# A change to a kernel

A Trainium2 kernel in raw Bass. Each change is traced through the code before it is run; then its result is given, and at the end why.

## The inputs

From the reference program:

~~~python
kernel_name = 'mk_macaron_d1_jaxref_r8_2b5938'
~~~

The reference program's inputs, by name, type and shape:

~~~text
L0_attn_x: float32 [8, 1024, 128]
L0_attn_Wq: float32 [128, 128]
L0_attn_bq: float32 [128]
L0_attn_Wk: float32 [128, 128]
L0_attn_bk: float32 [128]
L0_attn_Wv: float32 [128, 128]
L0_attn_bv: float32 [128]
L0_attn_Wo: float32 [128, 128]
L0_attn_bo: float32 [128]
L0_ffn_W_in: float32 [128, 128]
L0_ffn_in_norm_w: float32 [128]
L0_ffn_Wr: float32 [8, 128]
L0_ffn_expert_bias: float32 [8]
L0_ffn_Wg: float32 [8, 512, 128]
L0_ffn_Wu: float32 [8, 512, 128]
L0_ffn_Wd: float32 [8, 128, 512]
L0_ffn_enorm_w: float32 [8, 128]
L0_ffn_out_norm_w: float32 [128]
L0_ffn_W_out: float32 [128, 128]
~~~

## The kernel

This version passes the check below. Parts that the changes do not touch are left out, as marked.

~~~python
from contextlib import ExitStack
import concourse.bass as bass
import concourse.mybir as mybir
import numpy as np
F32, F32R, BF16, I32 = mybir.dt.float32, mybir.dt.float32r, mybir.dt.bfloat16, mybir.dt.int32
ALU, ACT, AX = mybir.AluOpType, mybir.ActivationFunctionType, mybir.AxisListType
P = 128
BATCH, SEQ = 8, 1024
TILES = BATCH * SEQ // P
FIRST = 2
QUAD = 4
GROUPS = TILES // QUAD
EXPERTS, TOP, FF = 8, 2, 512
CHUNKS = FF // P
SLOT_TILES = TILES * TOP + EXPERTS
HEADS, HD = 16, 8
HV = HD + 1
CHUNK_TILES = SEQ // P
KV = HEADS * HV * HD
LN_EPS = 1e-5
RMS_EPS = float(np.finfo(np.float32).eps)
ROW = P + 4
BACK = 4
OUT_ROWS = TOP * TILES * P
SCATTER_LAG = 7
def wait(engine, semaphore, value):
    if not isinstance(value, int) or value > 0:
        engine.wait_ge(semaphore, value)
def wait_apart(engine, semaphore, value, passed):
    engine.wait_ge(semaphore, value)
    engine.sem_inc(passed, 1)
THIRDS = [(0, 6 * HV * HD), (6 * HV * HD, 11 * HV * HD), (11 * HV * HD, KV)]
def least(a, b):
    return a if not isinstance(a, int) else min(a, b)
def staggered(engine, count, unroll, steps, before=None, back=2):
    most = max(lag for lag, _ in steps)
    depth = -(-(most + back) // unroll) * unroll
    def turn(base, k):
        for lag, fn in steps:
            i = base + k - lag
            if not isinstance(i, int) or 0 <= i < count:
                fn(i, (k - lag) % unroll)
    for t in range(depth):
        if before and t % unroll == 0:
            before(t)
        turn(t - t % unroll, t % unroll)
    with engine.Fori(depth // unroll, count // unroll) as body:
        t = body * unroll
        if before:
            before(t)
        for k in range(unroll):
            turn(t, k)
    for t in range(count, count + most):
        if before and t % unroll == 0:
            before(t)
        turn(t - t % unroll, t % unroll)
def build(nc, d):
    with ExitStack() as ctx:
        def sb(name, shape, dt=F32):
            return ctx.enter_context(nc.sbuf_tensor(name, shape, dt))
        def sem(name):
            return ctx.enter_context(nc.semaphore(name))
        x = sb("x", [P, TILES, P])
        w_in, w_out, wo = sb("w_in", [P, P]), sb("w_out", [P, P]), sb("w_o", [P, P])
# ... lines 65 to 74 left out
        ones = sb("ones", [P, P])
        head_mask = sb("head_mask", [P, HEADS * HV])
        iota_col = sb("iota_col", [P, SLOT_TILES])
        iota_bf = sb("iota_bf", [P, SLOT_TILES], BF16)
# ... lines 79 to 126 left out
        phi = sb("phi", [P, 4, 2 * P])
        v_one = sb("v_one", [P, 4, HEADS * HV])
        kv = sb("kv", [P, 2, KV])
        bqkv, bias_rest = kv[:, 0, 0:3 * P], kv[:, 1, 0:3 * P]
        intra = sb("intra", [P, 2, HEADS * HV])
        q_t = sb("q_t", [P, 4, P])
        state = sb("state", [P, 4, HEADS * HV])
        recip_den = sb("recip_den", [P, 2, HEADS])
        att = sb("att", [P, 2, P])
        att_t = sb("att_t", [P, 2, P])
        psum = ctx.enter_context(nc.psum_tensor("psum", [P, 8, 512], F32))
        h_dram = nc.dram_tensor("h_dram", [TILES * P, P], F32, kind="Internal").ap()
        out_dram = nc.dram_tensor("out_dram", [OUT_ROWS + SLOT_TILES * P, ROW], F32, kind="Internal").ap()
# ... lines 140 to 164 left out
        sums_done, read_done, reduced, q_turned, q_t_ready = sem("sums_done"), sem("read_done"), sem("reduced"), sem("q_turned"), sem("q_t_ready")
        state_done, state_ready, inter_done, total_done = sem("state_done"), sem("state_ready"), sem("inter_done"), sem("total_done")
        den_done, att_ready, att_turned, att_t_ready, o_done, att_added = (
            sem("den_done"), sem("att_ready"), sem("att_turned"), sem("att_t_ready"), sem("o_done"), sem("att_added"))
        ones_set, parts_made = sem("ones_set"), sem("parts_made")
        block = ctx.enter_context(nc.Block())
        def end_stage(engine, stage):
            engine.drain().then_inc(stage_done, 1)
            engine.wait_ge(stage_done, 5 * stage)
        SMALL_LOADS = [(w_in, "w_in"), (w_out, "w_out"), (wo, "wo"), (wr, "wr"), (wqkv, "wqkv"),
# ... lines 175 to 178 left out
        ROW_LOADS = [(enorm, "enorm"), (rbias, "rbias"), (bo, "bo")]
        N_LOADS = len(SMALL_LOADS) + len(ROW_LOADS) + 1
        @block.sync
        def _(sp):
# ... lines 183 to 192 left out
            def ffn(layer, stage):
                off = layer * GROUPS
                def store_h(i, u):
                    sp.wait_ge(h_scaled, off + i + 1)
                    sp.dma_start(h_dram[bass.ds(i * (QUAD * P), QUAD * P), :].rearrange("(k p) m -> p k m", p=P),
                                 h[:, u, :, :]).then_inc(h_stored[u], 16)
                staggered(sp, GROUPS, 2, [(0, store_h)])
                for p in range(2):
                    sp.wait_ge(h_stored[p], 8 * (off + GROUPS))
                end_stage(sp, stage)
                end_stage(sp, stage + 1)
                end_stage(sp, stage + 2)
                def load_back(i, u):
                    wait(sp, mixed, off + i - 3)
                    for w in range(TOP):
                        rows = out_dram[bass.ds((i * QUAD + w * TILES) * P, QUAD * P), :]
                        sp.dma_start(back[:, u, w, :, :], rows.rearrange("(k p) m -> p k m", p=P)
                                     ).then_inc(back_loaded[u], 16)
                def store_x(i, u):
                    sp.wait_ge(x_added, off + i + 1)
                    sp.dma_start(out_tok[:, bass.ds(i * QUAD, QUAD), :], x[:, bass.ds(i * QUAD, QUAD), :]).then_inc(x_stored, 16)
                if layer == 0:
                    staggered(sp, GROUPS, BACK, [(0, load_back)], back=4)
                else:
                    staggered(sp, GROUPS, BACK, [(0, load_back), (5, store_x)], back=4)
                end_stage(sp, stage + 3)
            ffn(0, 2)
# ... lines 220 to 223 left out
        def _(pe):
            end_stage(pe, 1)
            def ffn(layer, stage):
                off = layer * GROUPS
                def turn_ln(i, u):
                    pe.wait_ge(normed, off + i + 1)
                    wait(pe, ln_t_ready, off + i - 1)
                    for k in range(QUAD):
                        last = pe.transpose(psum[:, u, k * P:(k + 1) * P], ln[:, u, k, :], ident[:, :])
                    last.then_inc(ln_turned, 1)
                def product_in(i, u):
                    pe.wait_ge(ln_t_ready, off + i + 1)
                    wait(pe, h_scaled, off + i - 1)
                    for k in range(QUAD):
                        last = pe.matmul(psum[:, 2 + u, k * P:(k + 1) * P], ln_t[:, u, k * P:(k + 1) * P], w_in[:, :],
                                         start=True, stop=True)
                    last.then_inc(h_product, 1)
                def turn_h(i, u):
                    pe.wait_ge(h_scaled, off + i + 1)
                    wait(pe, h_t_ready, off + i - 1)
                    for k in range(QUAD):
                        last = pe.transpose(psum[:, 4 + u, k * P:(k + 1) * P], h[:, u, k, :], ident[:, :])
                    last.then_inc(h_turned, 1)
                def router(i, u):
                    pe.wait_ge(h_t_ready, off + i + 1)
                    wait(pe, logits_kept, off + i - 1)
                    for k in range(QUAD):
                        last = pe.matmul(psum[:, 6 + u, k * EXPERTS:(k + 1) * EXPERTS], h_t[:, u, k * P:(k + 1) * P],
                                         wr[:, :], start=True, stop=True)
                    last.then_inc(logits_done, 1)
                staggered(pe, GROUPS, 2, [(3, product_in), (2, turn_ln), (5, turn_h), (6, router)])
                end_stage(pe, stage)
                pe.wait_ge(route_pe, layer * 2 + 1)
                pe.matmul(psum[:, 0, 0:EXPERTS], before_here[:, :], picks_here[:, :], start=True, stop=True)
                pe.matmul(psum[:, 1, 0:EXPERTS], ones[:, :], picks_here[:, :], start=True, stop=True).then_inc(route_act, 1)
                def place(i, u):
                    pe.wait_ge(hot_ready, layer * TOP * TILES + i + 1)
                    pe.matmul(psum[:, 2, 0:SLOT_TILES], hot_place[:, u, :], hot_row[:, u, :],
                              start=False, stop=False, skip_group_check=True).then_inc(hot_used, 1)
                pe.wait_ge(route_pe, layer * 2 + 2)
                pe.matmul(psum[:, 2, 0:SLOT_TILES], hot_place[:, 0, :], hot_row[:, 0, :],
                          start=True, stop=False, skip_group_check=True).then_inc(route_act, 1)
                staggered(pe, TOP * TILES, 4, [(0, place)])
                end_stage(pe, stage + 1)
                pe.wait_ge(experts_loaded, 48)
# ... lines 269 to 271 left out
                def read_experts(t):
                    pe.load(registers, tile_expert[0:1, bass.ds(t + 1, 4)])
                    for k in range(4):
                        weights_at[k] = pe.snap(registers[k], min_val=0, max_val=(EXPERTS - 1) * P)
                def turn_slots(i, u):
                    pe.wait_ge(gathered[u], 4 * (experts_off + i) - 4 * u + 16)
                    wait(pe, slot_ht_ready, experts_off + i - 1)
                    pe.transpose(psum[:, 7 * (u % 2), 0:P], slot_h[:, u, :], ident[:, :]).then_inc(slot_turned, 1)
                def gate_and_up(i, u):
                    pe.wait_ge(slot_ht_ready, experts_off + i + 1)
                    wait(pe, act_done, experts_off + i - 1)
                    pe.wait_ge(gate_fetched, experts_off + i + 1)
                    pe.wait_ge(up_fetched, experts_off + i + 1)
                    for c in range(CHUNKS):
                        pe.matmul(psum[:, 1 + u % 2, c * P:(c + 1) * P], gate_now[:, u % 2, c * P:(c + 1) * P],
                                  slot_ht[:, u % 2, :], start=True, stop=True)
                    for c in range(CHUNKS):
                        last = pe.matmul(psum[:, 3 + u % 2, c * P:(c + 1) * P], up_now[:, u % 2, c * P:(c + 1) * P],
                                         slot_ht[:, u % 2, :], start=True, stop=True)
                    last.then_inc(gate_up, 1)
                def down(i, u):
                    pe.wait_ge(act_done, experts_off + i + 1)
                    wait(pe, slot_ready, experts_off + i - 1)
                    at = weights_at[(u + 2) % 4]
                    for c in range(CHUNKS):
                        last = pe.matmul(psum[:, 5 + u % 2, 0:P], act_t[:, u % 2, c * P:(c + 1) * P], wd[:, bass.ds(at * CHUNKS + c * P, P)],
                                         start=(c == 0), stop=(c == CHUNKS - 1))
                    last.then_inc(down_done, 1)
                staggered(pe, SLOT_TILES, 4, [(0, turn_slots), (1, gate_and_up), (2, down)], before=read_experts)
                end_stage(pe, stage + 2)
                def turn_mix(i, u):
                    pe.wait_ge(mix_scaled, off + i + 1)
                    wait(pe, mix_t_ready, off + i - 1)
                    for k in range(QUAD):
                        last = pe.transpose(psum[:, u, k * P:(k + 1) * P], h[:, u, k, :], ident[:, :])
                    last.then_inc(mix_turned, 1)
                def product_out(i, u):
                    pe.wait_ge(mix_t_ready, off + i + 1)
                    wait(pe, x_added, off + i - 1)
                    for k in range(QUAD):
                        last = pe.matmul(psum[:, 2 + u, k * P:(k + 1) * P], h_t[:, u, k * P:(k + 1) * P], w_out[:, :],
                                         start=True, stop=True)
                    last.then_inc(y_done, 1)
                staggered(pe, GROUPS, 2, [(5, product_out), (4, turn_mix)])
                end_stage(pe, stage + 3)
            def attention():
                def turn_ln(i, u):
                    if u % QUAD == 0:
                        q = u // QUAD
                        pe.wait_ge(a_normed, i + QUAD)
                        wait(pe, a_ln_t, i)
                        wait(pe, att_added, i - 11)
                        for k in range(QUAD):
                            last = pe.transpose(psum[:, 0, k * P:(k + 1) * P], ln[:, q, k, :], ident[:, :])
                        last.then_inc(a_turned, QUAD)
                def product_qkv(i, u):
                    q, k = u // QUAD, u % QUAD
                    pe.wait_ge(a_ln_t, i - k + QUAD)
                    wait(pe, a_exps, i)
                    pe.matmul(psum[:, 1, 0:3 * P], ln_t[:, q, k * P:(k + 1) * P], wqkv[:, :], start=True, stop=False)
                    pe.matmul(psum[:, 1, 0:3 * P], part_ones[0:65, :], bias_parts[0:65, :], start=False, stop=True).then_inc(qkv_done, 1)
                def turn_q(i, u):
                    pe.wait_ge(phi_ready, i + 1)
                    wait(pe, q_t_ready, i)
                    wait(pe, att_t_ready, i - 4)
                    pe.transpose(psum[:, 6, 0:P], phi[:, u % 4, 0:P], ident[:, :]).then_inc(q_turned, 1)
                def add_state(i, u):
                    wait(pe, state_ready, i)
                    pe.wait_ge(phi_ready, i + 1)
                    pe.matmul(psum[:, 5, 0:HEADS * HV], phi[:, u % 4, P:2 * P], v_one[:, u % 4, :],
                              start=(u == 0), stop=(u == CHUNK_TILES - 1), skip_group_check=True).then_inc(state_done, 1)
                def sums(i, u):
                    pe.wait_ge(kv_ready, i + 1)
                    for n, (a, b) in enumerate(THIRDS):
                        wait(pe, read_done, 3 * i + n - 2)
                        pe.matmul(psum[:, 2 + n, 0:b - a], upto_here[:, :], kv[:, u % 2, a:b], start=True, stop=True).then_inc(sums_done, 1)
                def read_state(i, u):
                    pe.wait_ge(q_t_ready, i + 1)
                    wait(pe, state_ready, i)
                    wait(pe, total_done, i)
                    pe.matmul(psum[:, 7, 0:HEADS * HV], q_t[:, u % 4, :], state[:, (u + 3) % 4, :], start=True, stop=True).then_inc(inter_done, 1)
                def turn_att(i, u):
                    pe.wait_ge(att_ready, i + 1)
                    wait(pe, att_t_ready, i)
                    wait(pe, q_t_ready, least(i + 5, TILES))
                    pe.transpose(psum[:, 6, 0:P], att[:, u % 2, :], ident[:, :]).then_inc(att_turned, 1)
                def product_o(i, u):
                    pe.wait_ge(att_t_ready, i + 1)
                    wait(pe, att_added, i)
                    wait(pe, a_ln_t, least(i + 15 - (u + 3) % QUAD, TILES))
                    pe.matmul(psum[:, 0, 0:P], att_t[:, u % 2, :], wo[:, :], start=True, stop=True).then_inc(o_done, 1)
                staggered(pe, TILES, CHUNK_TILES, [(13, turn_att), (8, turn_q), (3, turn_ln), (8, add_state), (8, sums),
                                                   (4, product_qkv), (11, read_state), (14, product_o)])
                end_stage(pe, 6)
            ffn(0, 2)
            attention()
            ffn(1, 7)
        @block.scalar
        def _(act_e):
            end_stage(act_e, 1)
            def ffn(layer, stage):
                off = layer * GROUPS
                def root_variance(i, u):
                    act_e.wait_ge(stats_done, off + i + 1)
                    wait(act_e, normed, off + i - 1)
                    act_e.activation(std[:, u, :], mean_var[:, u, :, 1], ACT.Sqrt, bias=eps_ln[:, 0:1]).then_inc(std_ready, 1)
                def keep_ln_t(i, u):
                    act_e.wait_ge(ln_turned, off + i + 1)
                    wait(act_e, h_product, off + i - 1)
                    act_e.activation(ln_t[:, u, :], psum[:, u, :], ACT.Copy).then_inc(ln_t_ready, 1)
                def square_h(i, u):
                    act_e.wait_ge(h_product, off + i + 1)
                    wait(act_e, h_scaled, off + i - 1)
                    for k in range(QUAD):
                        last = act_e.activation(squares[:, u, k, :], psum[:, 2 + u, k * P:(k + 1) * P], ACT.Square,
                                                accum_out=sumsq[:, u, k:k + 1])
                    last.then_inc(sumsq_done, 1)
                    act_e.wait_ge(sumsq_done, off + i + 1)
                    act_e.activation(rms[:, u, :], sumsq[:, u, :], ACT.Sqrt, scale=1.0 / P, bias=eps_rms[:, 0:1]).then_inc(rms_ready, 1)
                def keep_h_t(i, u):
                    act_e.wait_ge(h_turned, off + i + 1)
                    wait(act_e, logits_done, off + i - 1)
                    act_e.activation(h_t[:, u, :], psum[:, 4 + u, :], ACT.Copy, scale=in_norm[:, 0:1]).then_inc(h_t_ready, 1)
                staggered(act_e, GROUPS, 2, [(3, square_h), (2, keep_ln_t), (5, keep_h_t), (0, root_variance)])
                end_stage(act_e, stage)
                act_e.wait_ge(route_exp, 2 * layer + 1)
                act_e.activation(gates[:, :, :], scratch[:, :, :], ACT.Exp).then_inc(route_exp, 1)
                end_stage(act_e, stage + 1)
                n0 = layer * SLOT_TILES
                registers = [act_e.alloc_register(f"act_expert_{layer}_{k}") for k in range(4)]
                weights_at = {}
                def read_experts(t):
                    act_e.load(registers, tile_expert[0:1, bass.ds(t + 3, 4)])
                    for k in range(4):
                        weights_at[k] = act_e.snap(registers[k], min_val=0, max_val=(EXPERTS - 1) * P)
                def fetch_up(i, u):
                    if layer == 0 and isinstance(i, int) and i == 0:
                        act_e.wait_ge(experts_loaded, 48)
                    wait(act_e, gate_up, n0 + i - 1)
                    act_e.activation(up_now[:, u % 2, :], wu[:, bass.ds(weights_at[u] * CHUNKS, FF)], ACT.Copy).then_inc(up_fetched, 1)
                def keep_slot_ht(i, u):
                    act_e.wait_ge(slot_turned, n0 + i + 1)
                    wait(act_e, gate_up, n0 + i - 1)
                    act_e.activation(slot_ht[:, u % 2, :], psum[:, 7 * (u % 2), 0:P], ACT.Copy, scale=in_norm[:, 0:1]).then_inc(slot_ht_ready, 1)
                def silu_gate(i, u):
                    act_e.wait_ge(gate_up, n0 + i + 1)
                    wait(act_e, act_done, n0 + i - 1)
                    act_e.activation(silu[:, u % 2, :], psum[:, 1 + u % 2, :], ACT.Silu).then_inc(silu_done, 1)
                def square_slots(i, u):
                    act_e.wait_ge(down_done, n0 + i + 1)
                    wait(act_e, scattered[u], 4 * (n0 + i) - 4 * u)
                    act_e.activation(slot_sq[:, u, :], psum[:, 5 + u % 2, 0:P], ACT.Square,
                                     accum_out=slot_out[:, u, P:P + 1]).then_inc(slot_sumsq, 1)
                staggered(act_e, SLOT_TILES, 4, [(0, keep_slot_ht), (0, fetch_up), (1, silu_gate), (2, square_slots)],
                          before=read_experts, back=4)
                end_stage(act_e, stage + 2)
                def root_back(i, u):
                    act_e.wait_ge(back_loaded[u], 8 * (off + i + BACK) - 8 * u)
                    wait(act_e, mixed, off + i - 1)
                    act_e.activation(back_rms[:, u % 2, :, :], back[:, u, :, :, P], ACT.Sqrt, scale=1.0 / P,
                                     bias=eps_rms[:, 0:1]).then_inc(back_rms_ready, 1)
                def square_mix(i, u):
                    act_e.wait_ge(mixed, off + i + 1)
                    wait(act_e, mix_rrms, off + i - 1)
                    for k in range(QUAD):
                        last = act_e.activation(squares[:, u % 2, k, :], ln[:, u % 2, k, :], ACT.Square,
                                                accum_out=sumsq[:, u % 2, k:k + 1])
                    last.then_inc(mix_sumsq, 1)
                    act_e.wait_ge(mix_sumsq, off + i + 1)
                    act_e.activation(rms[:, u % 2, :], sumsq[:, u % 2, :], ACT.Sqrt, scale=1.0 / P, bias=eps_rms[:, 0:1]).then_inc(mix_rms_ready, 1)
                def keep_mix_t(i, u):
                    act_e.wait_ge(mix_turned, off + i + 1)
                    wait(act_e, y_done, off + i - 1)
                    act_e.activation(h_t[:, u % 2, :], psum[:, u % 2, :], ACT.Copy, scale=out_norm[:, 0:1]).then_inc(mix_t_ready, 1)
                staggered(act_e, GROUPS, BACK, [(2, square_mix), (0, root_back), (4, keep_mix_t)])
                end_stage(act_e, stage + 3)
            def attention():
                def root_variance(i, u):
                    if u % QUAD == 0:
                        q = u // QUAD
                        act_e.wait_ge(a_stats, i + QUAD)
                        wait(act_e, a_rstd, i - QUAD)
                        act_e.activation(std[:, q, :], mean_var[:, q, :, 1], ACT.Sqrt, bias=eps_ln[:, 0:1]).then_inc(a_std, QUAD)
                def keep_ln_t(i, u):
                    if u % QUAD == 0:
                        q = u // QUAD
                        act_e.wait_ge(a_turned, i + QUAD)
                        wait(act_e, qkv_done, i - QUAD)
                        act_e.activation(ln_t[:, q, :], psum[:, 0, :], ACT.Copy).then_inc(a_ln_t, QUAD)
                def normalise(i, u):
                    if u % QUAD == 0:
                        q = u // QUAD
                        act_e.wait_ge(a_shift, i + QUAD)
                        wait(act_e, a_turned, i - QUAD)
                        for k in range(QUAD):
                            last = act_e.activation(ln[:, q, k, :], x[:, bass.ds(i + k, 1), :].rearrange("p a m -> p (a m)"),
                                                    ACT.Identity, scale=rstd[:, q, k:k + 1], bias=shift[:, q, k:k + 1])
                        last.then_inc(a_normed, QUAD)
                def elu_parts(i, u):
                    act_e.wait_ge(qkv_done, i + 1)
                    wait(act_e, phi_ready, i - 1)
                    act_e.activation(exps[:, u % 2, :], psum[:, 1, 0:2 * P], ACT.Exp)
                    act_e.activation(relus[:, u % 2, :], psum[:, 1, 0:2 * P], ACT.Relu)
                    wait(act_e, state_done, i - 3)
                    wait(act_e, kv_ready, i - 3)
                    act_e.activation(v_one[:, u % 4, :].rearrange("p (h e) -> p h e", h=HEADS)[:, :, 0:HD],
                                     psum[:, 1, 2 * P:3 * P].rearrange("p (h d) -> p h d", h=HEADS), ACT.Copy).then_inc(a_exps, 1)
                def keep_q_t(i, u):
                    act_e.wait_ge(q_turned, i + 1)
                    wait(act_e, inter_done, i - 3)
                    act_e.activation(q_t[:, u % 4, :], psum[:, 6, 0:P], ACT.Copy).then_inc(q_t_ready, 1)
                def keep_att_t(i, u):
                    act_e.wait_ge(att_turned, i + 1)
                    wait(act_e, o_done, i - 1)
                    act_e.activation(att_t[:, u % 2, :], psum[:, 6, 0:P], ACT.Copy).then_inc(att_t_ready, 1)
                staggered(act_e, TILES, CHUNK_TILES, [(13, keep_att_t), (5, elu_parts), (8, keep_q_t), (3, keep_ln_t),
                                                      (1, root_variance), (2, normalise)])
                end_stage(act_e, 6)
# ... lines 490 to 492 left out
        @block.gpsimd
        def _(pool):
            pool.memset(slot_out[:, :, :], 0.0)
            end_stage(pool, 1)
            def ffn(layer, stage):
                end_stage(pool, stage)
                end_stage(pool, stage + 1)
                n0 = layer * SLOT_TILES
                def gather(i, u):
                    wait(pool, slot_turned, n0 + i - 3)
                    pool.tensor_copy(gather_now[:, u:u + 1], gather_row[:, bass.ds(i, 1)]).then_inc(gather_indexed, 1)
                    wait_apart(pool, gather_indexed, n0 + i + 1, passed)
                    pool.indirect_dma_start(out=slot_h[:, u, :], out_offset=None, in_=h_dram[:, :],
                                            in_offset=bass.IndirectOffsetOnAxis(ap=gather_now[:, u:u + 1], axis=0)
                                            ).then_inc(gathered[u], 16)
                def scatter(i, u):
                    pool.wait_ge(slot_ready, n0 + i + 1)
                    pool.tensor_copy(scatter_now[:, u:u + 1], scatter_row[:, bass.ds(i, 1)]).then_inc(scatter_indexed, 1)
                    wait_apart(pool, scatter_indexed, n0 + i + 1, passed)
                    pool.indirect_dma_start(out=out_dram[:, :],
                                            out_offset=bass.IndirectOffsetOnAxis(ap=scatter_now[:, u:u + 1], axis=0),
                                            in_=slot_out[:, u, :], in_offset=None).then_inc(scattered[u], 16)
                staggered(pool, SLOT_TILES, 4, [(0, gather), (SCATTER_LAG, scatter)])
                for u in range(4):
                    pool.wait_ge(scattered[u], 4 * (n0 + SLOT_TILES))
                end_stage(pool, stage + 2)
                end_stage(pool, stage + 3)
            def attention():
                def products(i, u):
                    pool.wait_ge(phi_ready, i + 1)
                    wait(pool, sums_done, 3 * i - 3)
                    k = phi[:, u % 4, P:2 * P].rearrange("p (h d) -> p h d", h=HEADS)
                    v = v_one[:, u % 4, :].rearrange("p (h e) -> p h e", h=HEADS)
                    pool.tensor_tensor(kv[:, u % 2, :].rearrange("p (h e d) -> p h e d", h=HEADS, e=HV),
                                       k.unsqueeze(2).broadcast_to([P, HEADS, HV, HD]),
                                       v.unsqueeze(3).broadcast_to([P, HEADS, HV, HD]), ALU.mult).then_inc(kv_ready, 1)
                def add_bo(i, u):
                    pool.wait_ge(a_normed, i + 1)
                    xt = x[:, bass.ds(i, 1), :].rearrange("p a m -> p (a m)")
                    pool.tensor_tensor(xt, xt, bo[:, :], ALU.add).then_inc(bo_added, 1)
                def halve(i, u):
                    pool.wait_ge(read_done, 3 * i + 3)
                    pairs = read[:, u % 2, :].rearrange("p (n d) -> p n d", d=HD)
                    pool.tensor_tensor(pairs[:, :, 0:HD // 2], pairs[:, :, 0:HD // 2], pairs[:, :, HD // 2:HD], ALU.add).then_inc(halved, 1)
                staggered(pool, TILES, CHUNK_TILES, [(7, products), (10, halve), (7, add_bo)])
                end_stage(pool, 6)
            ffn(0, 2)
            attention()
            ffn(1, 7)
        @block.vector
        def _(dve):
            step = [0]
            dve.memset(ones[:, :], 1.0)
            dve.memset(v_one[:, :, :], 1.0)
            dve.memset(state[:, :, :], 0.0)
            dve.memset(tile_expert[:, :], 0)
            dve.memset(eps_ln[:, :], LN_EPS)
            dve.memset(eps_rms[:, :], RMS_EPS).then_inc(ones_set, 1)
            dve.wait_ge(loaded, 16 * N_LOADS)
            dve.tensor_copy(iota_bf[:, :], iota_col[:, :])
            made = [0]
            def parts(instruction):
                made[0] += 1
                instruction.then_inc(parts_made, 1)
                dve.wait_ge(parts_made, made[0])
            parts(dve.memset(kv[:, 0, 4 * P:5 * P], 0.0))
            for p in (0, 32, 64):
                last = dve.memset(kv[p:p + 1, 0, 4 * P:5 * P], 1.0)
            parts(last)
            parts(dve.tensor_copy(part_ones[:, :], kv[:, 0, 4 * P:5 * P]))
            parts(dve.tensor_copy(bias_parts[:, :], bqkv))
            parts(dve.tensor_tensor(bias_rest, bqkv, bias_parts[:, :], ALU.subtract))
            parts(dve.tensor_copy(bias_parts[32:64, :], kv[32:64, 1, 0:3 * P]))
            parts(dve.tensor_copy(bias_parts[64:96, :], kv[64:96, 1, 0:3 * P]))
            parts(dve.tensor_tensor(kv[64:96, 1, 0:3 * P], kv[64:96, 1, 0:3 * P], bias_parts[64:96, :], ALU.subtract))
            parts(dve.tensor_copy(bias_parts[64:96, :], kv[64:96, 1, 0:3 * P]))
            end_stage(dve, 1)
            def ffn(layer, stage):
                off = layer * GROUPS
                def statistics(i, u):
                    if layer == 0 and isinstance(i, int) and i in (0, FIRST):
                        dve.wait_ge(first_loaded if i == 0 else rest_loaded, 16)
                    wait(dve, std_ready, off + i - 1)
                    for k in range(QUAD):
                        last = dve.bn_stats(stats[:, u, k, :], x[:, bass.ds(i * QUAD + k, 1), :].rearrange("p a m -> p (a m)"))
                    last.then_inc(bn_done, 1)
                    wait_apart(dve, bn_done, off + i + 1, passed)
                    for k in range(QUAD):
                        last = dve.bn_aggr(mean_var[:, u, k, :], stats[:, u, k, :])
                    last.then_inc(stats_done, 1)
                def normalise(i, u):
                    dve.wait_ge(std_ready, off + i + 1)
                    dve.reciprocal(rstd[:, u, :], std[:, u, :]).then_inc(rstd_done, 1)
                    wait(dve, ln_turned, off + i - 1)
                    dve.wait_ge(rstd_done, off + i + 1)
                    for k in range(QUAD):
                        last = dve.tensor_scalar(ln[:, u, k, :], x[:, bass.ds(i * QUAD + k, 1), :].rearrange("p a m -> p (a m)"),
                                                 mean_var[:, u, k, 0:1], rstd[:, u, k:k + 1], ALU.subtract, ALU.mult)
                    last.then_inc(normed, 1)
                def scale_h(i, u):
                    dve.wait_ge(rms_ready, off + i + 1)
                    dve.reciprocal(rrms[:, u, :], rms[:, u, :]).then_inc(rrms_done, 1)
                    wait(dve, h_turned, off + i - 1)
                    wait(dve, h_stored[u], 8 * (off + i) - 8 * u)
                    dve.wait_ge(rrms_done, off + i + 1)
                    dve.tensor_tensor(h[:, u, :, :], psum[:, 2 + u, :].rearrange("p (k m) -> p k m", m=P),
                                      rrms[:, u, :].unsqueeze(2).broadcast_to([P, QUAD, P]), ALU.mult).then_inc(h_scaled, 1)
                def keep_logits(i, u):
                    dve.wait_ge(logits_done, off + i + 1)
                    dve.tensor_copy(logits[:, bass.ds(i * QUAD, QUAD), :].rearrange("p k e -> p (k e)"),
                                    psum[:, 6 + u, 0:QUAD * EXPERTS]).then_inc(logits_kept, 1)
                staggered(dve, GROUPS, 2, [(4, scale_h), (1, normalise), (0, statistics), (7, keep_logits)])
                end_stage(dve, stage)
                def then(instruction):
                    step[0] += 1
                    instruction.then_inc(route_step, 1)
                    dve.wait_ge(route_step, step[0])
                def over_experts(ap):
                    return ap.unsqueeze(2).broadcast_to([P, TILES, EXPERTS])
                def over_tiles(ap):
                    return ap.unsqueeze(1).broadcast_to([P, TILES, EXPERTS])
                then(dve.tensor_tensor(scratch[:, :, :], logits[:, :, :], over_tiles(rbias[:, :]), ALU.add))
                diagonal = wide[:, 0:TILES * EXPERTS * EXPERTS].rearrange("p (t n) -> p t n", t=TILES)[:, :, 0:EXPERTS * EXPERTS:EXPERTS + 1]
                then(dve.memset(diagonal, 0.0))
# ... lines 617 to 624 left out
                then(last)
                then(dve.tensor_reduce(slot_of[:, :, :], beats[:, :, :, :], AX.X, ALU.add))
                then(dve.tensor_scalar(picked[:, :, :], slot_of[:, :, :], float(TOP) - 0.5, None, ALU.is_lt))
                then(dve.tensor_scalar(scratch[:, :, :], picked[:, :, :], -1.0, 1e30, ALU.add, ALU.mult))
                then(dve.tensor_tensor(scratch[:, :, :], scratch[:, :, :], logits[:, :, :], ALU.add))
                then(dve.tensor_reduce(per_token[:, 0, :], scratch[:, :, :], AX.X, ALU.max))
                dve.tensor_tensor(scratch[:, :, :], scratch[:, :, :], over_experts(per_token[:, 0, :]),
                                  ALU.subtract).then_inc(route_exp, 1)
                dve.tensor_reduce(picks_here[:, :], picked[:, :, :].rearrange("p t e -> p e t"), AX.X, ALU.add).then_inc(route_pe, 1)
                dve.wait_ge(route_exp, 2 * layer + 2)
                then(dve.tensor_reduce(per_token[:, 0, :], gates[:, :, :], AX.X, ALU.add))
                then(dve.reciprocal(per_token[:, 1, :], per_token[:, 0, :]))
                then(dve.tensor_tensor(gates[:, :, :], gates[:, :, :], over_experts(per_token[:, 1, :]), ALU.mult))
# ... lines 638 to 640 left out
                then(dve.tensor_tensor(over, counts[:, :].unsqueeze(2).broadcast_to([P, EXPERTS, TILES]),
                                       row_tmp[:, 0:TILES].unsqueeze(1).broadcast_to([P, EXPERTS, TILES]), ALU.is_gt))
                then(dve.tensor_reduce(tile_count[:, :], over, AX.X, ALU.add))
                then(dve.tensor_tensor_scan(tile_end[:, :], ones[:, 0:EXPERTS], tile_count[:, :], 0.0, ALU.mult, ALU.add))
                then(dve.tensor_tensor(first_slot[:, :], tile_end[:, :], tile_count[:, :], ALU.subtract))
                then(dve.scalar_tensor_tensor(out=first_slot[:, :], in0=first_slot[:, :], scalar=float(P),
                                              in1=psum[:, 0, 0:EXPERTS], op0=ALU.mult, op1=ALU.add))
                for e in range(EXPERTS):
                    last = dve.tensor_tensor_scan(slot_of[:, :, e], ones[:, 0:TILES], picked[:, :, e],
                                                  first_slot[:, e:e + 1], ALU.mult, ALU.add)
                then(last)
                then(dve.tensor_tensor(slot_of[:, :, :], slot_of[:, :, :], picked[:, :, :], ALU.subtract))
                then(dve.tensor_tensor(slot_of[:, :, :], slot_of[:, :, :], picked[:, :, :], ALU.mult))
                then(dve.tensor_reduce(pair_slot[:, 1, :], slot_of[:, :, :], AX.X, ALU.max))
                then(dve.tensor_reduce(per_token[:, 0, :], slot_of[:, :, :], AX.X, ALU.add))
                then(dve.tensor_tensor(pair_slot[:, 0, :], per_token[:, 0, :], pair_slot[:, 1, :], ALU.subtract))
                then(dve.tensor_tensor(scratch[:, :, :], slot_of[:, :, :], over_experts(pair_slot[:, 1, :]), ALU.is_equal))
                then(dve.tensor_tensor(scratch[:, :, :], scratch[:, :, :], gates[:, :, :], ALU.mult))
                then(dve.tensor_reduce(pair_gate[:, 1, :], scratch[:, :, :], AX.X, ALU.add))
                then(dve.tensor_tensor(scratch[:, :, :], gates[:, :, :], scratch[:, :, :], ALU.subtract))
                then(dve.tensor_reduce(pair_gate[:, 0, :], scratch[:, :, :], AX.X, ALU.add))
                then(dve.tensor_copy(pair_int[:, 0, :, :], pair_slot[:, :, :]))
                then(dve.tensor_scalar(pair_int[:, 1, :, :], pair_int[:, 0, :, :], P - 1, None, ALU.bitwise_and))
# ... lines 664 to 666 left out
                then(dve.tensor_tensor(ended, tile_end[:, :].unsqueeze(1).broadcast_to([P, SLOT_TILES, EXPERTS]),
                                       iota_col[:, :].unsqueeze(2).broadcast_to([P, SLOT_TILES, EXPERTS]), ALU.is_le))
                then(dve.tensor_reduce(row_tmp[:, :], ended, AX.X, ALU.add))
                then(dve.tensor_scalar(row_tmp[:, :], row_tmp[:, :], float(EXPERTS - 1), float(P), ALU.min, ALU.mult))
                then(dve.tensor_copy(tile_expert[:, 3:3 + SLOT_TILES], row_tmp[:, :]))
# ... lines 672 to 676 left out
                def one_hots(i, u):
                    wait(dve, hot_used, layer * TOP * TILES + i - 3)
                    dve.tensor_scalar(hot_place[:, u, :], iota_bf[:, 0:P], slots[:, bass.ds(i, 1)], None, ALU.is_equal)
                    dve.tensor_scalar(hot_row[:, u, :], iota_bf[:, :], tiles[:, bass.ds(i, 1)], pair_row[:, bass.ds(i, 1)],
                                      ALU.is_equal, ALU.mult).then_inc(hot_ready, 1)
                staggered(dve, TOP * TILES, 4, [(0, one_hots)], back=4)
                dve.wait_ge(hot_used, (layer + 1) * TOP * TILES)
                then(dve.tensor_scalar(row_of[:, :], psum[:, 2, 0:SLOT_TILES], -1.0, None, ALU.add))
                then(dve.tensor_scalar(row_tmp[:, :], row_of[:, :], 0.0, None, ALU.is_lt))
                then(dve.tensor_tensor(row_tmp[:, :], row_tmp[:, :], spare_row[:, :], ALU.mult))
                then(dve.tensor_tensor(row_tmp[:, :], row_tmp[:, :], row_of[:, :], ALU.add))
                then(dve.tensor_copy(scatter_row[:, :], row_tmp[:, :]))
                then(dve.tensor_scalar(row_tmp[:, :], row_of[:, :], float(TILES * P), -float(TILES * P), ALU.is_ge, ALU.mult))
                then(dve.tensor_tensor(row_tmp[:, :], row_tmp[:, :], row_of[:, :], ALU.add))
                then(dve.tensor_scalar(row_tmp[:, :], row_tmp[:, :], 0.0, None, ALU.max))
                then(dve.tensor_copy(gather_row[:, :], row_tmp[:, :]))
# ... lines 693 to 696 left out
                def read_experts(t):
                    dve.load(registers, tile_expert[0:1, bass.ds(t + 1, 6)])
                    for k in range(6):
                        norm_at[k] = dve.snap(registers[k], min_val=0, max_val=(EXPERTS - 1) * P)
                def fetch_gate(i, u):
                    if layer == 0 and isinstance(i, int) and i == 0:
                        dve.wait_ge(experts_loaded, 48)
                    wait(dve, gate_up, n0 + i - 1)
                    dve.tensor_copy(gate_now[:, u % 2, :], wg[:, bass.ds(norm_at[u + 2] * CHUNKS, FF)]).then_inc(gate_fetched, 1)
                def times_up(i, u):
                    dve.wait_ge(silu_done, n0 + i + 1)
                    wait(dve, down_done, n0 + i - 1)
                    dve.tensor_tensor(act_t[:, u % 2, :], silu[:, u % 2, :], psum[:, 3 + u % 2, :], ALU.mult).then_inc(act_done, 1)
                def scale_slots(i, u):
                    dve.wait_ge(slot_sumsq, n0 + i + 1)
                    at = norm_at[(u + 2) % 4]
                    dve.tensor_tensor(slot_out[:, u, 0:P], psum[:, 5 + u % 2, 0:P], enorm[:, bass.ds(at, P)], ALU.mult).then_inc(slot_ready, 1)
                staggered(dve, SLOT_TILES, 4, [(0, fetch_gate), (1, times_up), (2, scale_slots)], before=read_experts)
                end_stage(dve, stage + 2)
                def mix(i, u):
# ... lines 717 to 727 left out
                    for k in range(QUAD):
                        last = dve.scalar_tensor_tensor(out=ln[:, u % 2, k, :], in0=back[:, u, 1, k, 0:P],
                                                        scalar=back_scale[:, u % 2, 1, k:k + 1], in1=scaled_lo[:, u % 2, k, :],
                                                        op0=ALU.mult, op1=ALU.add)
                    last.then_inc(mixed, 1)
                def scale_mix(i, u):
                    dve.wait_ge(mix_rms_ready, off + i + 1)
                    dve.reciprocal(rrms[:, u % 2, :], rms[:, u % 2, :]).then_inc(mix_rrms, 1)
                    wait(dve, mix_turned, off + i - 1)
                    dve.wait_ge(mix_rrms, off + i + 1)
                    dve.tensor_tensor(h[:, u % 2, :, :], ln[:, u % 2, :, :],
                                      rrms[:, u % 2, :].unsqueeze(2).broadcast_to([P, QUAD, P]), ALU.mult).then_inc(mix_scaled, 1)
                def add_x(i, u):
                    dve.wait_ge(y_done, off + i + 1)
                    xs = x[:, bass.ds(i * QUAD, QUAD), :].rearrange("p k m -> p (k m)")
                    dve.scalar_tensor_tensor(out=xs, in0=psum[:, 2 + u % 2, :], scalar=0.5, in1=xs, op0=ALU.mult,
                                             op1=ALU.add).then_inc(x_added, 1)
                staggered(dve, GROUPS, BACK, [(6, add_x), (3, scale_mix), (1, mix)])
                end_stage(dve, stage + 3)
            def attention():
                def statistics(i, u):
                    if u % QUAD == 0:
                        q = u // QUAD
                        wait(dve, a_std, i - QUAD)
                        for k in range(QUAD):
                            last = dve.bn_stats(stats[:, q, k, :], x[:, bass.ds(i + k, 1), :].rearrange("p a m -> p (a m)"))
                        last.then_inc(a_bn, QUAD)
                        wait_apart(dve, a_bn, i + QUAD, passed)
                        for k in range(QUAD):
                            last = dve.bn_aggr(mean_var[:, q, k, :], stats[:, q, k, :])
                        last.then_inc(a_stats, QUAD)
                def reciprocals(i, u):
                    if u % QUAD == 0:
                        q = u // QUAD
                        dve.wait_ge(a_std, i + QUAD)
                        wait(dve, a_normed, i - QUAD)
                        dve.reciprocal(rstd[:, q, :], std[:, q, :]).then_inc(a_rstd, QUAD)
                        dve.wait_ge(a_rstd, i + QUAD)
                        dve.scalar_tensor_tensor(out=shift[:, q, :], in0=mean_var[:, q, :, 0], scalar=-1.0, in1=rstd[:, q, :],
                                                 op0=ALU.mult, op1=ALU.mult).then_inc(a_shift, QUAD)
                def make_phi(i, u):
                    dve.wait_ge(a_exps, i + 1)
                    wait(dve, state_done, i - 3)
                    wait(dve, kv_ready, i - 3)
                    dve.scalar_tensor_tensor(out=phi[:, u % 4, :], in0=exps[:, u % 2, :], scalar=1.0, in1=relus[:, u % 2, :],
                                             op0=ALU.min, op1=ALU.add).then_inc(phi_ready, 1)
                def keep_state(i, u):
                    dve.wait_ge(state_done, i + 1)
                    wait(dve, inter_done, i - 2)
                    if u == CHUNK_TILES - 1:
                        dve.memset(state[:, u % 4, :], 0.0).then_inc(state_ready, 1)
                        return
                    dve.tensor_tensor(state[:, u % 4, :], psum[:, 5, 0:HEADS * HV], head_mask[:, :], ALU.mult).then_inc(state_ready, 1)
                def read_sums(i, u):
                    q = phi[:, u % 4, 0:P].rearrange("p (h d) -> p h d", h=HEADS)
                    wait(dve, reduced, i - 1)
                    for n, (a, b) in enumerate(THIRDS):
                        h0, h1 = a // (HV * HD), b // (HV * HD)
                        dve.wait_ge(sums_done, 3 * i + n + 1)
                        dve.tensor_tensor(read[:, u % 2, a:b].rearrange("p (h e d) -> p h e d", e=HV, d=HD),
                                          psum[:, 2 + n, 0:b - a].rearrange("p (h e d) -> p h e d", e=HV, d=HD),
                                          q[:, h0:h1, :].unsqueeze(2).broadcast_to([P, h1 - h0, HV, HD]), ALU.mult).then_inc(read_done, 1)
                def reduce_sums(i, u):
                    dve.wait_ge(halved, i + 1)
                    wait(dve, att_ready, i - 1)
                    dve.tensor_reduce(intra[:, u % 2, :], read[:, u % 2, :].rearrange("p (n d) -> p n d", d=HD)[:, :, 0:HD // 2],
                                      AX.X, ALU.add).then_inc(reduced, 1)
                def divide(i, u):
                    dve.wait_ge(reduced, i + 1)
                    dve.wait_ge(inter_done, i + 1)
                    dve.tensor_tensor(intra[:, u % 2, :], intra[:, u % 2, :], psum[:, 7, 0:HEADS * HV], ALU.add).then_inc(total_done, 1)
                    dve.wait_ge(total_done, i + 1)
                    both = intra[:, u % 2, :].rearrange("p (h e) -> p h e", h=HEADS)
                    dve.reciprocal(recip_den[:, u % 2, :], both[:, :, HD]).then_inc(den_done, 1)
                    dve.wait_ge(den_done, i + 1)
                    wait(dve, att_turned, i - 1)
                    dve.tensor_tensor(att[:, u % 2, :].rearrange("p (h d) -> p h d", h=HEADS), both[:, :, 0:HD],
                                      recip_den[:, u % 2, :].unsqueeze(2).broadcast_to([P, HEADS, HD]), ALU.mult).then_inc(att_ready, 1)
                def add_x(i, u):
                    dve.wait_ge(o_done, i + 1)
                    dve.wait_ge(bo_added, i + 1)
                    xt = x[:, bass.ds(i, 1), :].rearrange("p a m -> p (a m)")
                    dve.tensor_tensor(xt, psum[:, 0, 0:P], xt, ALU.add).then_inc(att_added, 1)
                staggered(dve, TILES, CHUNK_TILES, [(15, add_x), (9, keep_state), (11, reduce_sums), (9, read_sums), (6, make_phi),
                                                    (12, divide), (2, reciprocals), (0, statistics)])
                end_stage(dve, 6)
            ffn(0, 2)
            attention()
            ffn(1, 7)
def kernel(L0_attn_x, L0_attn_Wq, L0_attn_bq, L0_attn_Wk, L0_attn_bk, L0_attn_Wv, L0_attn_bv, L0_attn_Wo, L0_attn_bo,
           L0_ffn_W_in, L0_ffn_in_norm_w, L0_ffn_Wr, L0_ffn_expert_bias, L0_ffn_Wg, L0_ffn_Wu, L0_ffn_Wd,
           L0_ffn_enorm_w, L0_ffn_out_norm_w, L0_ffn_W_out):
    import concourse.bacc as bacc
    from concourse.bass_utils import run_bass_kernel_spmd
    def laid(a):
        return np.ascontiguousarray(a)
    part, col = np.arange(P)[:, None], np.arange(P)[None, :]
    tiles = np.arange(SLOT_TILES)[None, :]
    head = np.arange(HEADS * HV)[None, :] // HV
    arrays = {
        "x": laid(np.reshape(L0_attn_x, (BATCH * SEQ, P))),
        "w_in": laid(np.transpose(L0_ffn_W_in)), "w_out": laid(np.transpose(L0_ffn_W_out)),
        "wo": laid(np.transpose(L0_attn_Wo)), "wr": laid(np.transpose(L0_ffn_Wr)),
        "wqkv": laid(np.concatenate([np.transpose(L0_attn_Wq), np.transpose(L0_attn_Wk), np.transpose(L0_attn_Wv)], 1)),
        "wg": laid(np.transpose(L0_ffn_Wg, (2, 0, 1)).reshape(P, EXPERTS * FF)),
        "wu": laid(np.transpose(L0_ffn_Wu, (2, 0, 1)).reshape(P, EXPERTS * FF)),
        "wd": laid(np.transpose(np.reshape(L0_ffn_Wd, (EXPERTS, P, CHUNKS, P)), (3, 0, 2, 1)).reshape(P, EXPERTS * FF)),
        "in_norm": laid(np.reshape(L0_ffn_in_norm_w, (P, 1))), "out_norm": laid(np.reshape(L0_ffn_out_norm_w, (P, 1))),
        "enorm": laid(np.reshape(L0_ffn_enorm_w, (EXPERTS * P,))), "rbias": laid(L0_ffn_expert_bias),
        "bqkv": laid(np.concatenate([L0_attn_bq, L0_attn_bk, L0_attn_bv])), "bo": laid(L0_attn_bo),
        "ident": laid((part == col).astype(np.float32)),
        "upto_here": laid((part <= col).astype(np.float32)),
        "before_here": laid((part < col).astype(np.float32)),
        "head_mask": laid((part // HD == head).astype(np.float32)),
        "iota_col": laid(np.broadcast_to(tiles, (P, SLOT_TILES)).astype(np.float32)),
        "pair_row": laid((1 + P * np.arange(TOP * TILES)[None, :] + part).astype(np.float32)),
        "spare_row": laid((OUT_ROWS + 1 + P * tiles + part).astype(np.float32)),
    }
    nc = bacc.Bacc("TRN2", target_bir_lowering=False, num_devices=1)
    d = {n: nc.dram_tensor("in_" + n, a.shape, F32, kind="ExternalInput").ap() for n, a in arrays.items()}
    d["out"] = nc.dram_tensor("out_x", (BATCH * SEQ, P), F32, kind="ExternalOutput").ap()
    build(nc, d)
    r = run_bass_kernel_spmd(nc, [{"in_" + n: a for n, a in arrays.items()}], core_ids=[0])
    return r.results[0]["out_x"].reshape(BATCH, SEQ, P)
~~~

## The check

Each version is built for the chip and then run in the instruction-level simulator with its race detector on. The run must end, and the outputs must be finite and agree with the reference within bounds. A version can fail by a data race, a semaphore race, a deadlock, NaN or inf, wrong values, a read of memory that it has not written, or a refusal by the build. The simulator fills memory that was never written with NaN and refuses most reads of bytes that still belong to an earlier tile.

## Change 1, to the kernel above

~~~diff
--- before.py
+++ after.py
@@ -17,6 +17,7 @@
 HV = HD + 1
 CHUNK_TILES = SEQ // P
 KV = HEADS * HV * HD
+HALF = 256
 LN_EPS = 1e-5
 RMS_EPS = float(np.finfo(np.float32).eps)
 ROW = P + 4
@@ -348,8 +349,8 @@
                 def read_state(i, u):
                     pe.wait_ge(q_t_ready, i + 1)
                     wait(pe, state_ready, i)
-                    wait(pe, total_done, i)
-                    pe.matmul(psum[:, 7, 0:HEADS * HV], q_t[:, u % 4, :], state[:, (u + 3) % 4, :], start=True, stop=True).then_inc(inter_done, 1)
+                    wait(pe, total_done, i - 1)
+                    pe.matmul(psum[:, 7, u % 2 * HALF:u % 2 * HALF + HEADS * HV], q_t[:, u % 4, :], state[:, (u + 3) % 4, :], start=True, stop=True).then_inc(inter_done, 1)
                 def turn_att(i, u):
                     pe.wait_ge(att_ready, i + 1)
                     wait(pe, att_t_ready, i)
@@ -360,7 +361,7 @@
                     wait(pe, att_added, i)
                     wait(pe, a_ln_t, least(i + 15 - (u + 3) % QUAD, TILES))
                     pe.matmul(psum[:, 0, 0:P], att_t[:, u % 2, :], wo[:, :], start=True, stop=True).then_inc(o_done, 1)
-                staggered(pe, TILES, CHUNK_TILES, [(13, turn_att), (8, turn_q), (3, turn_ln), (8, add_state), (8, sums),
+                staggered(pe, TILES, CHUNK_TILES, [(13, turn_att), (8, turn_q), (3, turn_ln), (8, sums), (8, add_state),
                                                    (4, product_qkv), (11, read_state), (14, product_o)])
                 end_stage(pe, 6)
             ffn(0, 2)
@@ -534,7 +535,7 @@
                     pool.wait_ge(read_done, 3 * i + 3)
                     pairs = read[:, u % 2, :].rearrange("p (n d) -> p n d", d=HD)
                     pool.tensor_tensor(pairs[:, :, 0:HD // 2], pairs[:, :, 0:HD // 2], pairs[:, :, HD // 2:HD], ALU.add).then_inc(halved, 1)
-                staggered(pool, TILES, CHUNK_TILES, [(7, products), (10, halve), (7, add_bo)])
+                staggered(pool, TILES, CHUNK_TILES, [(10, halve), (7, products), (7, add_bo)])
                 end_stage(pool, 6)
             ffn(0, 2)
             attention()
@@ -795,7 +796,8 @@
                 def divide(i, u):
                     dve.wait_ge(reduced, i + 1)
                     dve.wait_ge(inter_done, i + 1)
-                    dve.tensor_tensor(intra[:, u % 2, :], intra[:, u % 2, :], psum[:, 7, 0:HEADS * HV], ALU.add).then_inc(total_done, 1)
+                    dve.tensor_tensor(intra[:, u % 2, :], intra[:, u % 2, :], psum[:, 7, u % 2 * HALF:u % 2 * HALF + HEADS * HV],
+                                      ALU.add).then_inc(total_done, 1)
                     dve.wait_ge(total_done, i + 1)
                     both = intra[:, u % 2, :].rearrange("p (h e) -> p h e", h=HEADS)
                     dve.reciprocal(recip_den[:, u % 2, :], both[:, :, HD]).then_inc(den_done, 1)
@@ -808,7 +810,7 @@
                     dve.wait_ge(bo_added, i + 1)
                     xt = x[:, bass.ds(i, 1), :].rearrange("p a m -> p (a m)")
                     dve.tensor_tensor(xt, psum[:, 0, 0:P], xt, ALU.add).then_inc(att_added, 1)
-                staggered(dve, TILES, CHUNK_TILES, [(15, add_x), (9, keep_state), (11, reduce_sums), (9, read_sums), (6, make_phi),
+                staggered(dve, TILES, CHUNK_TILES, [(11, reduce_sums), (9, read_sums), (9, keep_state), (6, make_phi), (15, add_x),
                                                     (12, divide), (2, reciprocals), (0, statistics)])
                 end_stage(dve, 6)
             ffn(0, 2)
~~~

### Trace

1. The hunks in order.
- New constant `HALF = 256`.
- PE `read_state`: the wait becomes `total_done` at `i - 1`. The output in PSUM bank 7 moves to columns `u % 2 * HALF` onward, 144 wide.
- PE attention list: `sums` now precedes `add_state`, both at lag 8 (banks 2-4 and bank 5).
- Pool list: `halve` now precedes `products`, with lags unchanged.
- DVE `divide`: reads the same half of bank 7.
- DVE list: the order becomes `reduce_sums`, `read_sums`, `keep_state`, `make_phi`, `add_x`, `divide`, `reciprocals`, `statistics`. No lag changes.

2. Shapes and operands. `HEADS * HV` is 16 * 9 = 144. The halves are columns 0:144 and 256:400, and both lie inside the 512 fp32 columns of bank 7. `u` is a Python integer, and `CHUNK_TILES` is 8, so `u % 2` equals `i % 2` in the peeled turns and in the loop. DVE still has one PSUM input (bank 7) and one SBUF input (`intra`). Every operand is legal.

3. Do writer and reader agree? `read_state(0)` writes 0:144, and `divide(0)` reads it after `inter_done >= 1`. `read_state(1)` writes 256:400, and `divide(1)` reads it after `inter_done >= 2`. The last tile, 63, has u = 7 and uses 256:400. No column is read before it is written.

4. Reuse of one half. `read_state(2)` overwrites 0:144 after `total_done >= 1`, which `divide(0)` gives with its add, the only reader of PSUM in `divide`. `read_state(63)` waits for 62, which is `divide(61)`. Byte by byte, the write after read is closed. Each matmul has `start=True` and `stop=True`, so clearing the written-bits of the whole bank harms no accumulation; the other half keeps its data.

5. Can PE write one half of bank 7 while DVE reads the other? Take i = 20. `read_state(20)` writes 0:144 at PE turn 31 and waits for `total_done >= 19`, which is `divide(18)`. `divide(19)` reads 256:400 at DVE turn 31. The old wait `total_done >= 20` covered `divide(19)`; the new one does not. Another wait earlier on PE might still cover it, so all of them are needed.

6. The main PE waits up to `read_state(20)` in turn 31:
- `turn_att(18)`: `att_ready >= 19`, from `divide(18)`; also `att_t_ready >= 18` and `q_t_ready >= 23`.
- `turn_q(23)`: `phi_ready >= 24`, `q_t_ready >= 23`, `att_t_ready >= 19`. The last comes from `keep_att_t(18)`.
- `turn_ln(28)`: `att_added >= 17`, which is `add_x(16)` at DVE turn 31. That stands before `divide(19)` in the list.
- `sums(23)`: its last third needs `read_done >= 69`, all of `read_sums(22)` at DVE turn 31. This too precedes `divide(19)`.
- `add_state(23)`: `state_ready >= 23`, from `keep_state(22)`, again before `divide(19)`.
- `product_qkv(27)`: `a_exps >= 27`, from `elu_parts(26)`. That needs `phi_ready >= 25`, older than `divide(19)`.
- `read_state(20)`: `q_t_ready >= 21`, `state_ready >= 20`, `total_done >= 19`.
None of these reaches completion of `divide(19)`.

7. Is there an order the other way? `divide(19)` waits for `reduced >= 20` and `inter_done >= 20`, which is `read_state(19)`. It does not wait for `read_state(20)`. The matmul and the DVE read are therefore unordered in both directions. Both touch all 128 partitions of bank 7. The Trainium skill's page "PSUM — Partial Sum Buffer" says that TensorE writing and VectorE reading one bank and quadrant at once is a collision, even at disjoint columns, and that guards must go by bank rather than by address. The two halves are one 2 KiB bank.

8. Is the overlap likely or only formal? After `keep_state(22)` releases PE, PE has `add_state(23)`, two bias and qkv matmuls, then `read_state(20)`. DVE meanwhile has `make_phi(25)`, `add_x(16)` and the add of `divide(19)`. Both streams start from the same release and need a few short instructions, so the two accesses come close on many of the tiles. Exact times cannot be formed from the code.

9. Could the reorders deadlock? At turn t, DVE `reduce_sums(t-11)` needs Pool `halve(t-11)` from Pool turn t-1, which needs `read_sums(t-11)` from DVE turn t-2. `read_sums(t-9)` needs `sums(t-9)` from PE turn t-1. PE `sums(t-8)` needs `read_sums(t-9)` of DVE turn t and `products(t-8)` of Pool turn t-1. `add_state(t-8)` needs `keep_state(t-9)` of DVE turn t, whose own waits go to PE turn t-1. `turn_ln(t-3)` needs `add_x(t-15)` of DVE turn t; the steps now ahead of it need PE turn t-1, ACT turn t-1, Pool turn t-1 or older. `divide(t-12)` needs `read_state(t-12)` of PE turn t-1. There is no cycle.

10. Do the reorders break a buffer reuse? `kv`: `products(i)` waits for `sums_done >= 3i-3`, so `sums(i-2)` is over. `phi`: `make_phi(i)` waits for `state_done` and `kv_ready` at i-3. `turn_q(i-4)` still precedes `add_state(i-4)` on PE, and matmuls complete in program order; `read_sums(i-4)` is one DVE turn earlier and is covered by the wait of `read_sums(i-3)` for `sums(i-3)`, whose last third waits for `read_done >= 3(i-3)`. `read`: `read_sums(i)` waits for `reduced >= i-1`. `intra`: `reduce_sums(i)` waits for `att_ready >= i-1`. `state`: `keep_state(i)` waits for `inter_done >= i-2`, past `read_state(i-3)`. Bank 5: `add_state(i)` waits for `state_ready >= i`. Banks 2-4 keep a wait per third. All of these hold.

11. Are the other printed PSUM banks in attention shared by unordered engines? Bank 0 goes through `a_ln_t` and `att_added`, bank 1 through `a_exps`, bank 6 through `q_t_ready` and `att_t_ready`. Each waits for the previous reader before any new write, at whole-bank grain. Bank 7 is the only one where that discipline is dropped. The left-out part of `mix` belongs to another stage and does not bear on this.

12. Weighing. Values, addresses and progress come out right. The one fault is the missing order between `read_state(i)` and the add in `divide(i-1)`, from i = 1 onward: a conflict on bank 7 between a PE write and a DVE read. The forecast is a race report on that bank. The remaining doubt is that the columns are disjoint, so a detector that compared bytes alone would let the version pass.

Verdict before the run: it fails with a data race (chance of passing: 30 in 100).

### Result

The version failed with a data race.

~~~text
PsumBankConflict: PSUM bank conflict (core 0): PE WRITE(psum) and the earlier DVE READ(psum) both use PSUM bank 7, partitions 0-31, and nothing orders them: the earlier instruction is DVE instruction #1273 and engine PE is only synchronized with DVE instructions through #1271.
Prior Instruction I-7070 : DVE TensorTensor wait:S[inter_done]>=1 out=[dt.float32@intra_set:[[288, 128], [1, 144]]] in=[dt.float32@intra_set:[[288, 128], [1, 144]], dt.float32@psum_set+3584:[[4096, 128], [1, 144]]] op=AluOpType.add  update:S[total_done]++1
Current Instruction I-1337 :  PE Matmult wait:S[state_ready]>=1 out=[dt.float32@psum_set+3840:[[4096, 128], [1, 144]]] in=[dt.float32@state_set:[[576, 128], [1, 144]], dt.float32@q_t_set+128:[[512, 128], [1, 128]]] start_tensor_calc=True stop_tensor_calc=True tile_size=(128, 128) tile_position=(0, 0)  update:S[inter_done]++1
~~~

## Why change 1 failed

Another version passed the same check. Against the failing version (the hunks that bear on the fault; 3 others are left out):

~~~diff
--- before.py
+++ after.py
@@ -349,8 +348,8 @@
                 def read_state(i, u):
                     pe.wait_ge(q_t_ready, i + 1)
                     wait(pe, state_ready, i)
-                    wait(pe, total_done, i - 1)
-                    pe.matmul(psum[:, 7, u % 2 * HALF:u % 2 * HALF + HEADS * HV], q_t[:, u % 4, :], state[:, (u + 3) % 4, :], start=True, stop=True).then_inc(inter_done, 1)
+                    wait(pe, total_done, i)
+                    pe.matmul(psum[:, 7, 0:HEADS * HV], q_t[:, u % 4, :], state[:, (u + 3) % 4, :], start=True, stop=True).then_inc(inter_done, 1)
                 def turn_att(i, u):
                     pe.wait_ge(att_ready, i + 1)
                     wait(pe, att_t_ready, i)
@@ -793,11 +792,11 @@
                     wait(dve, att_ready, i - 1)
                     dve.tensor_reduce(intra[:, u % 2, :], read[:, u % 2, :].rearrange("p (n d) -> p n d", d=HD)[:, :, 0:HD // 2],
                                       AX.X, ALU.add).then_inc(reduced, 1)
-                def divide(i, u):
+                def add_inter(i, u):
                     dve.wait_ge(reduced, i + 1)
                     dve.wait_ge(inter_done, i + 1)
-                    dve.tensor_tensor(intra[:, u % 2, :], intra[:, u % 2, :], psum[:, 7, u % 2 * HALF:u % 2 * HALF + HEADS * HV],
-                                      ALU.add).then_inc(total_done, 1)
+                    dve.tensor_tensor(intra[:, u % 2, :], intra[:, u % 2, :], psum[:, 7, 0:HEADS * HV], ALU.add).then_inc(total_done, 1)
+                def divide(i, u):
                     dve.wait_ge(total_done, i + 1)
                     both = intra[:, u % 2, :].rearrange("p (h e) -> p h e", h=HEADS)
                     dve.reciprocal(recip_den[:, u % 2, :], both[:, :, HD]).then_inc(den_done, 1)
~~~

The message's pair is `read_state(1)` against the add in `divide(0)`. The PE output at offset 3840 is 7 * 512 + 256, with `q_t` at 128, so u is 1 or 5, and its wait for `state_ready` >= 1 makes i = 1. The DVE read at 3584 is the lower half and waits for `inter_done` >= 1.

`wait(pe, total_done, i - 1)` gives 0 at i = 1, so no wait is issued. The best cover PE has is `sums(4)`, which waits for all of `read_sums(3)`, and `add_state(4)`, which waits for `keep_state(3)`. That is likely the #1271 of the message. `make_phi(6)` and the add of `divide(0)` follow it, which gives #1273. `divide(0)` needs only `read_state(0)`, so neither direction is ordered.

The rule is in the message and in the Trainium skill's PSUM page: bank and quadrant count, and disjoint columns do not help.

The repair's `wait(pe, total_done, i)` makes the PE write follow the previous DVE read and cures the race. The return to `0:HEADS * HV` in writer and reader goes with it, because the two halves gained nothing in one bank.

A chip would be harmed whenever the two accesses overlap: that page reports a collision error, wrong data for colliding readers and status 1004. The overlap itself is not run.

The trace in hindsight. The forecast was right. Step 7 decided it, after step 6 had gone through PE's waits for a DVE step late enough. Its i = 20 example has the same shape as the reported i = 1, and step 12's "from i = 1 onward" matches the pair.

Step 8 is false in its example. It says "Both streams start from the same release" and that DVE meanwhile has `add_x(16)`. In PE turn 31, `turn_ln(28)` already waited for `att_added` >= 17, which is `add_x(16)`, and that stands after `keep_state(22)` on DVE. Only the add of `divide(19)` was left of those named. Its "come close on many of the tiles" was a guess.

The result settles step 12's doubt: for a PE write against a DVE read in PSUM the detector compares bank and quadrant, not bytes.

To carry over. When a PSUM buffer is doubled by columns inside one 2 KiB bank and the writer's wait is loosened by one trip, check that some other wait still orders the PE write after the other engine's read of the neighbouring half, because the order is owed per bank and quadrant.
